# A change to a kernel

A Trainium2 kernel in raw Bass. Each change is traced through the code before it is run; then its result is given, and at the end why.

## The inputs

From the reference program:

~~~python
kernel_name = 'mk_gnn_resnorm_d2_gnn_r8_3cdf98'
~~~

The reference program's inputs, by name, type and shape:

~~~text
x: float32 [12500, 256]
src: int32 [200000]
dst: int32 [200000]
edge_type_64: int32 [200000]
L0_gnn_query_emb: float32 [256]
L0_gnn_Wq: float32 [256, 256]
L0_gnn_bq: float32 [256]
L0_gnn_Wk: float32 [256, 256]
L0_gnn_bk: float32 [256]
L0_gnn_Wv: float32 [256, 256]
L0_gnn_bv: float32 [256]
L0_gnn_rel_w: float32 [64, 64]
L0_gnn_Wo: float32 [256, 256]
L0_gnn_bo: float32 [256]
L0_gnn_gamma: float32 [256]
L0_gnn_beta: float32 [256]
L1_gnn_W1: float32 [256, 256]
L1_gnn_b1: float32 [256]
L1_gnn_W2: float32 [256, 256]
L1_gnn_b2: float32 [256]
L1_gnn_wa1: float32 [256]
L1_gnn_ba1: float32 [1]
L1_gnn_wa2: float32 [256]
L1_gnn_ba2: float32 [1]
~~~

## The kernel

This version passes the check below. Parts that the changes do not touch are left out, as marked.

~~~python
import concourse.bass as bass
from concourse import mybir
from contextlib import ExitStack
fp32 = mybir.dt.float32
bf16 = mybir.dt.bfloat16
i32 = mybir.dt.int32
ALU = mybir.AluOpType
ACT = mybir.ActivationFunctionType
AX = mybir.AxisListType
P = 128
N = 12500
E = 200000
D = 256
H = 4
DH = D // H
# ... lines 16 to 19 left out
U = 4
# ... lines 21 to 23 left out
RING = 6
G = -(-(T + NB - 1) // TURN) * V
QUARTER = G // 4
S = G * U
BANKS = -(-S // 512)
C = S // P
AW = D + H
# ... lines 31 to 86 left out
def skewed(eng, stages, step=None):
    deepest = max(lag for lag, _ in stages)
# ... lines 89 to 112 left out
def gnn_kernel(nc, x, src, dst, edge_type, query, wq, bq, wk, bk, wv, bv, rel_w, wo, bo, gamma, beta,
               w1, b1, w2, b2, wa1, ba1, wa2, ba2, out):
    with ExitStack() as ctx:
        def sb(name, shape, dt=fp32):
            return ctx.enter_context(nc.sbuf_tensor(name, shape, dt))
# ... lines 118 to 125 left out
        t["node_tab"] = sb("node_tab", [P, NB * AW])
        t["ident"] = sb("ident", [P, P])
# ... lines 128 to 137 left out
        t["score"] = sb("score", [P, S * H])
# ... lines 139 to 148 left out
def project_and_sort(nc, t, query, wq, bq, wk, bk, wv, bv):
    x, tab, ident, ones = t["x"], t["node_tab"], t["ident"], t["ones"]
    with ExitStack() as ctx:
        def sb(name, shape, dt=fp32):
            return ctx.enter_context(nc.sbuf_tensor(name, shape, dt))
        def sem(name):
            return ctx.enter_context(nc.semaphore(name))
# ... lines 156 to 169 left out
        ps_xt = ctx.enter_context(nc.psum_tensor("ps_xt", [P, 2, P], fp32))
        ps_q = ctx.enter_context(nc.psum_tensor("ps_q", [P, D], fp32))
        ps_kv = [ctx.enter_context(nc.psum_tensor(f"ps_kv{u}", [P, 2 * D], fp32)) for u in range(2)]
        ps_flip = ctx.enter_context(nc.psum_tensor("ps_flip", [P, 4, 512], fp32))
# ... lines 174 to 192 left out
        def _(sp):
# ... lines 194 to 221 left out
        def _(pool):
# ... lines 223 to 226 left out
            for m, base in ((t["ident"], 0.0), (t["ident_h"], 0.0), (ones, 1.0)):
                step(nc.gpsimd.memset(m[:, :], base))
            for m in (t["ident"], t["ident_h"]):
# ... lines 230 to 251 left out
        def _(act):
# ... lines 253 to 260 left out
            def evacuate(b, u):
# ... lines 262 to 264 left out
                nc.scalar.activation(tab[:, bass.ds(b * AW, D)], ps_q[:, :], ACT.Copy, scale=float(DH) ** -0.5)\
# ... lines 266 to 279 left out
        def _(pe):
# ... lines 281 to 283 left out
            def transpose(b, u):
                pe.wait_ge(x_loaded[u], (b - u) * 8 + 16)
                for c in range(2):
                    last = nc.tensor.transpose(ps_xt[:, c, :], x_in[u][:, c * P:(c + 1) * P], ident[:, :])
                last.then_inc(xt_ready, 1)
            def body(b, u):
# ... lines 290 to 294 left out
                for o, (lo, hi) in ((ps_kv[u][:, :], (D, 3 * D)), (ps_q[:, :], (0, D))):
# ... lines 296 to 302 left out
            def flip(r):
                for bank in range(4):
                    pe.wait_ge(to_flip, 4 * r + bank + 1)
                    for c in range(4):
                        col = bank * 4 + c
                        last = nc.tensor.transpose(ps_flip[:, bank, c * P:(c + 1) * P],
                                                   keys[flip_from[r]][:, col * P:(col + 1) * P].bitcast(fp32), ident[:, :])
# ... lines 310 to 312 left out
        def _(dve):
# ... lines 314 to 322 left out
            step(dve.tensor_scalar(sign[:, 0:7], pbit[:, 0:7], -2.0, 1.0, ALU.mult, ALU.add))
# ... lines 324 to 372 left out
def build_steps(nc, t):
    with ExitStack() as ctx:
        def sb(name, shape, dt=fp32):
            return ctx.enter_context(nc.sbuf_tensor(name, shape, dt))
        def sem(name):
            return ctx.enter_context(nc.semaphore(name))
        names = (("dst", "src", "edge_type"), ("key",))
        raw = {n: t["score"][:, k * S:(k + 1) * S].bitcast(i32).rearrange("q (c e) -> q c e", e=P)
# ... lines 381 to 389 left out
        before = t["local1"][:, :].bitcast(bf16).rearrange("q (c k s) -> q c k s", k=2, s=P)
        hit = sb("hit", [P, C, 2, P])
        ps_tile = ctx.enter_context(nc.psum_tensor("ps_tile", [P, BANKS * 4, P], fp32))
        ps_val = [ctx.enter_context(nc.psum_tensor(f"ps_val{k}", [P, 4, P], fp32)) for k in range(BANKS)]
# ... lines 394 to 405 left out
        def _(sp):
# ... lines 407 to 417 left out
        def _(pool):
# ... lines 419 to 429 left out
        def _(act):
# ... lines 431 to 440 left out
        def _(dve):
# ... lines 442 to 444 left out
            def find_ends(layer):
                step(dve.tensor_scalar(last_block[:, :], node[layer][:, :, P - 1], 7, None, ALU.logical_shift_right))
                step(dve.tensor_scalar(tile_end[:, :, 1], last_block[:, :], partition[:, 0:1], None, ALU.add))
                step(dve.tensor_scalar(tile_end[:, 1:C, 0], tile_end[:, 0:C - 1, 1], -float(P), None, ALU.add))
                dve.tensor_tensor(before.rearrange("q c k s -> q (c k) s"), t["iota"][:, :].unsqueeze(1).broadcast_to([P, 2 * C, P]),
                                  tile_end[:, :, :].rearrange("q c k -> q (c k)").unsqueeze(2).broadcast_to([P, 2 * C, P]), ALU.is_gt)\
                    .then_inc(before_ready, 1)
                step(dve.tensor_copy(node[layer][:, :, :].bitcast(fp32), node[layer][:, :, :]))
            def find_hits(layer):
# ... lines 454 to 459 left out
                step(dve.tensor_tensor(block_row[:, :, :], iota_p[:, :].unsqueeze(1).broadcast_to([P, C, P]), ps_tile[:, 0:C, :],
                                       ALU.subtract))
                dve.sem_inc(tile_left, 1)
            def find_places(layer):
                for n, (l, v, chunks) in enumerate(fills):
                    if l == layer and v == 0:
                        dve.wait_ge(val_ready, n + 1)
                        dve.scalar_tensor_tensor(t[f"local{layer}"][:, chunks[0] * P:(chunks[-1] + 1) * P].rearrange("p (c s) -> p c s", s=P),
                                                 block_row[:, chunks[0]:chunks[-1] + 1, :], -float(P),
                                                 ps_val[n % BANKS][:, 0:len(chunks), :], ALU.mult, ALU.add).then_inc(val_left[n % BANKS], 1)
# ... lines 470 to 472 left out
                    step(dve.tensor_copy(t[f"places{layer}"][32 * quarter:32 * quarter + 1, :],
                                         row[32 * quarter:32 * quarter + 1, quarter * S // 4:(quarter + 1) * S // 4]))
            find_ends(0)
            step(dve.tensor_scalar(node[1][:, :, :], raw["key"][:, :, :], NODE_BITS, NODE_MASK,
                                   ALU.logical_shift_right, ALU.bitwise_and))
            find_hits(0)
            step(dve.tensor_scalar(raw["key"][:, :, :], raw["key"][:, :, :], NODE_MASK, None, ALU.bitwise_and))
            step(dve.tensor_copy(raw["key"][:, :, :].bitcast(fp32), raw["key"][:, :, :]))
            find_ends(1)
            find_places(0)
            store_places(0)
            step(dve.tensor_scalar(t["what"][:, 0, :], t["local0"][:, :], -1.0, float(P), ALU.max, ALU.min))
            find_hits(1)
            store_places(1)
            find_places(1)
        @block.tensor
        def _(pe):
            for layer in range(2):
                pe.wait_ge(before_ready, layer + 1)
                if layer:
                    pe.wait_ge(tile_left, 1)
                for j in range(BANKS):
                    chunks = range(j * 4, min(C, j * 4 + 4))
                    for k in range(2):
                        last = nc.tensor.matmul(ps_tile[:, chunks[0]:chunks[-1] + 1, :], t["ones_h"][:, :],
                                                before[:, chunks[0]:chunks[-1] + 1, k, :], start=(k == 0), stop=(k == 1))
                last.then_inc(tile_ready, 1)
                pe.wait_ge(hit_ready, layer + 1)
                if layer == 0:
                    pe.wait_ge(far_ready, 2)
                for n, (l, v, chunks) in enumerate(fills):
                    if l == layer:
                        if n >= BANKS:
                            pe.wait_ge(val_left[n % BANKS], n // BANKS)
                        for c in chunks:
                            near = [c - 1, c] if c else [c]
                            for a in near:
                                last = nc.tensor.matmul(ps_val[n % BANKS][:, c - chunks[0], :], arrays[layer][v][:, a, :].bitcast(fp32),
                                                        hit[:, c, a - c + 1, :], start=(a == near[0]), stop=(a == c))
                        last.then_inc(val_ready, 1)
def edge_scores(nc, t, rel_w):
    with ExitStack() as ctx:
        def sb(name, shape, dt=fp32):
            return ctx.enter_context(nc.sbuf_tensor(name, shape, dt))
        def pb(name, shape, dt=fp32):
            return ctx.enter_context(nc.psum_tensor(name, shape, dt))
        def sem(name):
            return ctx.enter_context(nc.semaphore(name))
        rel_in = sb("rel_in", [R, DH])
        rel_02 = sb("rel_02", [R, DH])
        rows = [sb(f"s_rows{u}", [P, U, D]) for u in range(RING)]
        prod = sb("prod", [P, U, D])
        what = t["what"]
        minus_p = sb("minus_p", [P, 1])
        apart = [sb(f"apart{u}", [P, 2, U, P], bf16) for u in range(2)]
        hot = [sb(f"hot{u}", [P, 2, U, P]) for u in range(2)]
        ps_what = [pb(f"ps_what{u}", [P, 2, U, P], bf16) for u in range(2)]
        ps_q = [pb(f"ps_q{u}", [P, U, D]) for u in range(2)]
        ps_rel = [pb(f"ps_rel{u}", [P, U, DH]) for u in range(2)]
        weights_in, rel_ready = sem("rel_in_sem"), sem("rel_ready")
        rows_in, rows_used = [sem(f"s_rows_in{u}") for u in range(RING)], sem("s_rows_used")
        minus_ready, turned, apart_ready, hot_ready = (sem(f"s_{n}") for n in ("minus_ready", "turned", "apart_ready", "hot_ready"))
        picked, picked_used, scored = sem("s_picked"), sem("s_picked_used"), sem("s_scored")
        block = ctx.enter_context(nc.Block())
        @block.sync
        def _(sp):
            sp.dma_start(rel_in[:, :], rel_w).then_inc(weights_in, 16)
        @block.gpsimd
        def _(pool):
            nc.gpsimd.iota(minus_p[:, :], [[1, 1]], base=0, channel_multiplier=-1,
                           allow_small_or_imprecise_dtypes=True).then_inc(minus_ready, 1)
            for g in range(G):
                if g >= RING:
                    pool.wait_ge(rows_used, g - RING + 1)
                for k in range(U):
                    pool.indirect_dma_start(out=rows[g % RING][:, k, :], out_offset=None, in_=t["k_rows"],
                                            in_offset=bass.IndirectOffsetOnAxis(ap=t["other0"][:, g * U + k:g * U + k + 1], axis=0))\
                        .then_inc(rows_in[g % RING], 16)
        @block.scalar
        def _(act):
            act.wait_ge(weights_in, 16)
            nc.scalar.mul(rel_02[:, :], rel_in[:, :], 0.2).then_inc(rel_ready, 1)
            act.wait_ge(minus_ready, 1)
            for g in range(G):
                act.wait_ge(turned, g + 1)
                nc.scalar.activation(apart[g % 2][:, :, :, :], ps_what[g % 2][:, :, :, :], ACT.Abs,
                                     bias=minus_p[:, 0:1]).then_inc(apart_ready, 1)
                act.wait_ge(apart_ready, g + 1)
                if g >= 2:
                    act.wait_ge(picked, g - 1)
                nc.scalar.activation(hot[g % 2][:, :, :, :], apart[g % 2][:, :, :, :], ACT.Relu,
                                     scale=-1.0, bias=t["ones"][:, 0:1]).then_inc(hot_ready, 1)
        @block.vector
        def _(dve):
            for g in range(G):
                by_head = rows[g % RING][:, :, :].rearrange("p k (h d) -> p k h d", h=H)
                dve.wait_ge(picked, g + 1)
                dve.wait_ge(rows_in[g % RING], 16 * U * (g // RING + 1))
                if g:
                    dve.wait_ge(scored, g)
                dve.tensor_tensor(prod[:, :, :].rearrange("p k (h d) -> p k h d", h=H), by_head,
                                  ps_rel[g % 2][:, :, :].unsqueeze(2).broadcast_to([P, U, H, DH]), ALU.add).then_inc(rows_used, 1)
                dve.wait_ge(rows_used, g + 1)
                dve.tensor_tensor(prod[:, :, :], prod[:, :, :], ps_q[g % 2][:, :, :], ALU.mult).then_inc(picked_used, 1)
                dve.wait_ge(picked_used, g + 1)
                dve.tensor_reduce(t["score"][:, g * U * H:(g + 1) * U * H],
                                  prod[:, :, :].rearrange("p k (h d) -> p (k h) d", h=H), AX.X, ALU.add).then_inc(scored, 1)
            dve.wait_ge(scored, G)
        @block.tensor
        def _(pe):
            def spread(g):
                if g >= 2:
                    pe.wait_ge(apart_ready, g - 1)
                for n in range(2):
                    for k in range(U):
                        number = what[:, n, g * U + k:g * U + k + 1].broadcast_to([P, P])
                        last = nc.tensor.transpose(ps_what[g % 2][:, n, k, :], number, t["ident_h"][:, :])
                last.then_inc(turned, 1)
            pe.wait_ge(rel_ready, 1)
            spread(0)
            for g in range(G):
                blocks = blocks_of(nc, pe, t["places0"], g)
                if g + 1 < G:
                    spread(g + 1)
                pe.wait_ge(hot_ready, g + 1)
                if g >= 2:
                    pe.wait_ge(picked_used, g - 1)
                for k in range(U):
                    nc.tensor.matmul(ps_rel[g % 2][:, k, :], hot[g % 2][0:R, 1, k, :], rel_02[:, :], start=True, stop=True)
                for k in range(U):
                    last = nc.tensor.matmul(ps_q[g % 2][:, k, :], hot[g % 2][:, 0, k, :],
                                            t["node_tab"][:, bass.ds(blocks[k] * AW, D)], start=True, stop=True)
                last.then_inc(picked, 1)
def softmax_numerators(nc, t):
    with ExitStack() as ctx:
        def sb(name, shape, dt=fp32):
            return ctx.enter_context(nc.sbuf_tensor(name, shape, dt))
        def sem(name):
            return ctx.enter_context(nc.semaphore(name))
        W = S * H
        tab = t["node_tab"]
        y, fwd, bwd = tab[:, 0:W], tab[:, W:2 * W], tab[:, 2 * W:3 * W]
        loc, valid, pen = (tab[:, 3 * W + k * S:3 * W + (k + 1) * S] for k in range(3))
        score = t["score"]
        def by_edge(v):
            return v.rearrange("q (c e) -> q c e", e=P)
        def by_head(v):
            return v.rearrange("q (c h e) -> q c h e", h=H, e=P)
        def all_heads(v):
            return by_edge(v).unsqueeze(2).broadcast_to([P, C, H, P])
        restart = sb("restart", [P, W + 1])
        differs = by_edge(fwd[:, 0:S])
        ends = sb("ends", [P, 4, C, H])
        rows = [score[0:H, k * S:(k + 1) * S] for k in range(4)]
        cont = sb("cont", [H, S + 1])
        reach = t["rel"][0:H, :]
        carry = [v[0:H, :] for v in (valid, pen)]
        ps_y = [ctx.enter_context(nc.psum_tensor(f"ps_y{u}", [P, H, P], fp32)) for u in range(2)]
        ps_rows = ctx.enter_context(nc.psum_tensor("ps_rows", [P, 4 * 512], fp32))
        ps_carry = ctx.enter_context(nc.psum_tensor("ps_carry", [P, 2, C, H], fp32))
        y_turned, y_copied, loc_turned, loc_copied = sem("y_turned"), sem("y_copied"), sem("loc_turned"), sem("loc_copied")
        ends_ready, ends_turned, ends_copied = sem("ends_ready"), sem("ends_turned"), sem("ends_copied")
        carry_ready, carry_turned = sem("carry_ready"), sem("carry_turned")
        less_max, w_turned, w_copied = sem("less_max"), sem("w_turned"), sem("w_copied")
        dve_step, differs_ready, restart_ready = sem("dve_step4"), sem("differs_ready"), sem("restart_ready")
        block = ctx.enter_context(nc.Block())
        @block.tensor
        def _(pe):
            ident = t["ident"]
            for c in range(C):
                last = nc.tensor.transpose(ps_rows[:, c * P:(c + 1) * P], t["local0"][:, c * P:(c + 1) * P], ident[:, :])
            last.then_inc(loc_turned, 1)
            for c in range(C):
                if c >= 2:
                    pe.wait_ge(y_copied, c - 1)
                s = score[:, c * P * H:(c + 1) * P * H].rearrange("p (s h) -> p h s", h=H)
                for h in range(H):
                    last = nc.tensor.transpose(ps_y[c % 2][:, h, :], s[:, h, :], ident[:, :])
                last.then_inc(y_turned, 1)
            pe.wait_ge(ends_ready, 1)
            pe.wait_ge(loc_copied, 1)
            for k in range(4):
                if k:
                    pe.wait_ge(ends_copied, k)
                for c in range(C):
                    last = nc.tensor.transpose(ps_rows[0:H, c * P:(c + 1) * P], ends[:, k, c, :], ident[:, :])
                last.then_inc(ends_turned, 1)
            pe.wait_ge(carry_ready, 1)
            for k in range(2):
                for c in range(C):
                    last = nc.tensor.transpose(ps_carry[:, k, c, :], carry[k][:, c * P:(c + 1) * P], ident[0:H, 0:H])
            last.then_inc(carry_turned, 1)
            for c in range(C):
# ... lines 666 to 668 left out
                for h in range(H):
                    last = nc.tensor.transpose(ps_y[c % 2][:, h, :], by_head(y)[:, c, h, :], ident[:, :])
                last.then_inc(w_turned, 1)
        @block.gpsimd
        def _(pool):
# ... lines 674 to 676 left out
        def _(act):
# ... lines 678 to 683 left out
            nc.scalar.activation(by_head(restart[:, 0:W])[:, :, :, 1:P], differs[:, :, 1:P].unsqueeze(2).broadcast_to([P, C, H, P - 1]),
# ... lines 685 to 688 left out
            for c in range(C):
                act.wait_ge(w_turned, c + 1)
                nc.scalar.activation(score[:, c * P * H:(c + 1) * P * H].rearrange("p (s h) -> p h s", h=H), ps_y[c % 2][:, :, :],
# ... lines 692 to 694 left out
        def _(dve):
# ... lines 696 to 705 left out
            step(dve.tensor_tensor(by_head(y), by_head(y), all_heads(pen), ALU.add))
            dve.wait_ge(restart_ready, 1)
            step(dve.tensor_tensor_scan(fwd, restart[:, 0:W], y, LOWEST, ALU.add, ALU.max))
            step(dve.tensor_tensor_scan(bwd[:, ::-1], restart[:, W:0:-1], y[:, ::-1], LOWEST, ALU.add, ALU.max))
            step(dve.tensor_copy(ends[:, 0, :, :], by_head(fwd)[:, :, :, P - 1]))
            step(dve.tensor_copy(ends[:, 1, :, :], by_head(bwd)[:, :, :, 0]))
            for k, edge, none in ((2, P - 1, 2.0), (3, 0, 1.0)):
                shape = [P, C, H]
                at = by_edge(loc)[:, :, edge:edge + 1].broadcast_to(shape)
                step(dve.tensor_scalar(ends[:, k, :, :], at, none, None, ALU.add))
                step(dve.tensor_tensor(ends[:, k, :, :], ends[:, k, :, :], by_edge(valid)[:, :, edge:edge + 1].broadcast_to(shape), ALU.mult))
# ... lines 717 to 723 left out
            for k, shift in ((0, 0), (1, 1)):
                step(dve.tensor_tensor(reach[:, :], first_node[:, :], cont[:, shift:shift + S], ALU.mult))
                step(dve.tensor_scalar(reach[:, :], reach[:, :], 1.0, -LOWEST, ALU.subtract, ALU.mult))
                if k == 0:
                    step(dve.tensor_tensor_scan(leave_end[:, :], reach[:, :], leave_end[:, :], LOWEST, ALU.add, ALU.max))
                else:
                    step(dve.tensor_tensor_scan(leave_start[:, ::-1], reach[:, ::-1], leave_start[:, ::-1], LOWEST, ALU.add, ALU.max))
# ... lines 731 to 733 left out
            step(dve.tensor_tensor(carry[0][:, 1:S], leave_end[:, 0:S - 1], cont[:, 1:S], ALU.add))
            step(dve.tensor_tensor(carry[1][:, 0:S - 1], leave_start[:, 1:S], cont[:, 1:S], ALU.add))
# ... lines 736 to 740 left out
            step(dve.tensor_tensor_scan(fwd, restart[:, 0:W], y, LOWEST, ALU.add, ALU.max))
            step(dve.tensor_tensor_scan(bwd[:, ::-1], restart[:, W:0:-1], y[:, ::-1], LOWEST, ALU.add, ALU.max))
# ... lines 743 to 750 left out
def aggregate(nc, t):
    with ExitStack() as ctx:
        def sb(name, shape, dt=fp32):
            return ctx.enter_context(nc.sbuf_tensor(name, shape, dt))
        def sem(name):
            return ctx.enter_context(nc.semaphore(name))
        tab = t["node_tab"]
        rows = [sb(f"a_rows{u}", [P, U, D]) for u in range(RING)]
        hot = [sb(f"a_hot{u}", [P, U, P]) for u in range(2)]
        terms = [sb(f"a_terms{u}", [P, U, AW]) for u in range(2)]
        ps_sum = [ctx.enter_context(nc.psum_tensor(f"ps_sum{u}", [P, U, 512], fp32)) for u in range(2)]
        rows_in, rows_used = [sem(f"a_rows_in{u}") for u in range(RING)], sem("a_rows_used")
        hot_ready, weights_ready, summed, added = sem("a_hot_ready"), sem("a_weights_ready"), sem("a_summed"), sem("a_added")
        cleared = sem("a_cleared")
        block = ctx.enter_context(nc.Block())
        @block.gpsimd
        def _(pool):
            for g in range(G):
                if g >= RING:
                    pool.wait_ge(rows_used, g - RING + 1)
                for k in range(U):
                    pool.indirect_dma_start(out=rows[g % RING][:, k, :], out_offset=None, in_=t["v_rows"],
                                            in_offset=bass.IndirectOffsetOnAxis(ap=t["other0"][:, g * U + k:g * U + k + 1], axis=0))\
                        .then_inc(rows_in[g % RING], 16)
        @block.scalar
        def _(act):
            for g in range(G):
                if g >= 2:
                    act.wait_ge(summed, g - 1)
                nc.scalar.copy(terms[g % 2][:, :, D:AW],
                               t["score"][:, g * U * H:(g + 1) * U * H].rearrange("p (k h) -> p k h", h=H))\
                    .then_inc(weights_ready, 1)
        @block.vector
        def _(dve):
            def weigh(g):
                if g >= 2:
                    dve.wait_ge(summed, g - 1)
                local = t["local0"][:, g * U:(g + 1) * U].unsqueeze(2).broadcast_to([P, U, P])
                dve.tensor_tensor(hot[g % 2][:, :, :], t["iota"][:, :].unsqueeze(1).broadcast_to([P, U, P]), local, ALU.is_equal)\
                    .then_inc(hot_ready, 1)
                dve.wait_ge(rows_in[g % RING], 16 * U * (g // RING + 1))
                weight = t["score"][:, g * U * H:(g + 1) * U * H].rearrange("p (k h) -> p k h", h=H)
                dve.tensor_tensor(terms[g % 2][:, :, 0:D].rearrange("p k (h d) -> p k h d", h=H),
                                  rows[g % RING][:, :, :].rearrange("p k (h d) -> p k h d", h=H),
                                  weight.unsqueeze(3).broadcast_to([P, U, H, DH]), ALU.mult).then_inc(rows_used, 1)
            def add(g):
                blocks = blocks_of(nc, dve, t["places0"], g)
                dve.wait_ge(summed, g + 1)
                for k in range(U):
                    acc = tab[:, bass.ds(blocks[k] * AW, AW)]
                    if g * U + k:
                        dve.wait_ge(added, g * U + k)
                    dve.tensor_tensor(acc, acc, ps_sum[g % 2][:, k, 0:AW], ALU.add).then_inc(added, 1)
            dve.memset(tab[:, 0:S * H], 0.0).then_inc(cleared, 1)
            dve.wait_ge(cleared, 1)
            for g in range(G):
                if g >= LAG:
                    add(g - LAG)
                weigh(g)
            for g in range(G - LAG, G):
                add(g)
            dve.wait_ge(added, G * U)
        @block.tensor
        def _(pe):
            for g in range(G):
                pe.wait_ge(hot_ready, g + 1)
                pe.wait_ge(weights_ready, g + 1)
                pe.wait_ge(rows_used, g + 1)
                if g >= 2:
                    pe.wait_ge(added, (g - 1) * U)
                for k in range(U):
                    last = nc.tensor.matmul(ps_sum[g % 2][:, k, 0:AW], hot[g % 2][:, k, :], terms[g % 2][:, k, :],
                                            start=True, stop=True)
                last.then_inc(summed, 1)
def update_nodes(nc, t, wo, bo, gamma, beta, w1, b1, w2, b2, wa1, ba1, wa2, ba2):
    with ExitStack() as ctx:
        def sb(name, shape, dt=fp32):
            return ctx.enter_context(nc.sbuf_tensor(name, shape, dt))
        def ring(name, shape):
            return [sb(f"{name}{u}", shape) for u in range(4)]
        def pb(name, shape):
            return ctx.enter_context(nc.psum_tensor(name, shape, fp32))
        def sem(name):
            return ctx.enter_context(nc.semaphore(name))
        tab, ident, ones_h = t["node_tab"], t["ident"], t["ones_h"]
        w_o, w_12 = sb("w_o", [P, 2, D]), sb("w_12", [P, 2, 2 * D])
        wide = {n: sb(f"wide_{n}", [P, D]) for n in ("gamma", "beta", "wa1", "wa2")}
        ba = sb("ba", [P, 2])
        b_row, b_rest = (t["rel"][0:3 * D // P, P * k:P * (k + 1)] for k in range(2))
        b_part = [t["local0"][0:3 * D // P, :].bitcast(bf16)[:, P * k:P * (k + 1)] for k in range(3)]
        b_parts = sb("b_parts6", [3, 3 * D], bf16)
        x_in, v_in, xj = ring("n_x", [P, D]), ring("n_v", [P, D]), ring("n_xj", [P, XW])
        msg, y, z, x1 = ([t["score"][:, (4 * k + u) * D:(4 * k + u + 1) * D] for u in range(4)] for k in range(4))
        msg_t, x1_t = ring("n_msg_t", [P, 2, P]), ring("n_x1_t", [P, 2, P])
        h02, small = ring("n_h02", [P, 2 * D]), ring("n_small", [P, 48])
        junk, eps, zero = sb("junk", [P, D]), sb("n_eps", [P, 1]), sb("n_zero", [P, 1])
        ps_t = [pb(f"ps_t{k}", [P, 2, P]) for k in range(2)]
        ps_o = [pb(f"ps_o{k}", [P, D]) for k in range(2)]
        ps_h = [pb(f"ps_h{k}", [P, 2 * D]) for k in range(2)]
        weights_in, v_loaded, x_loaded = sem("n_weights_in"), [sem(f"n_v_loaded{u}") for u in range(4)], [sem(f"n_x_loaded{u}") for u in range(4)]
        msg_ready, msg_turned, msg_t_ready, o_ready = sem("msg_ready"), sem("msg_turned"), sem("msg_t_ready"), sem("o_ready")
        var_ready, std_ready, scale_ready, normed = ([sem(f"{n}{k}") for k in range(2)] for n in ("var_ready", "std_ready", "scale_ready", "normed"))
        z_ready, x1_turned, x1_t_ready, h_ready = sem("z_ready"), sem("x1_turned"), sem("x1_t_ready"), sem("h_ready")
        h02_ready, xj_ready, pads_set = sem("h02_ready"), sem("xj_ready"), sem("xj_pads_set")
        x1_stored, xj_stored = [sem(f"x1_stored{u}") for u in range(4)], [sem(f"xj_stored{u}") for u in range(4)]
        dve_step, pool_step = sem("dve_step6"), sem("pool_step6")
        dve_turn, b_parts_in = sem("n_turn"), sem("n_b_parts_in")
        block = ctx.enter_context(nc.Block())
        @block.sync
        def _(sp):
            sp.dma_start(w_o[:, :, :], wo.rearrange("(c p) n -> p c n", p=P)).then_inc(weights_in, 16)
            for k, (w, b) in enumerate(((w1, b1), (w2, b2))):
                sp.dma_start(w_12[:, :, k * D:(k + 1) * D], w.rearrange("(c p) n -> p c n", p=P)).then_inc(weights_in, 16)
                sp.dma_start(b_row[2 * k + 2:2 * k + 4, :], b.rearrange("(a n) -> a n", n=P)).then_inc(weights_in, 16)
            sp.dma_start(b_row[0:2, :], bo.rearrange("(a n) -> a n", n=P)).then_inc(weights_in, 16)
            for n, a in (("gamma", gamma), ("beta", beta), ("wa1", wa1), ("wa2", wa2)):
                sp.dma_start(wide[n][:, :], a.partition_broadcast(P)).then_inc(weights_in, 16)
            for k, a in enumerate((ba1, ba2)):
                sp.dma_start(ba[:, k:k + 1], a.partition_broadcast(P)).then_inc(weights_in, 16)
            def load_v(b, s):
                if not early(b, 4):
                    sp.wait_ge(msg_ready, b - 3)
                r = rows_of(b)
                sp.dma_start(v_in[s][0:r, :], t["v_rows"][bass.ds(b * P, r), :]).then_inc(v_loaded[s], 16)
            def load_x(b, s):
                if not early(b, 4):
                    sp.wait_ge(z_ready, b - 3)
                r = rows_of(b)
                sp.dma_start(x_in[s][0:r, :], t["x"][bass.ds(b * P, r), :]).then_inc(x_loaded[s], 16)
            def store_x1(b, s):
                r = rows_of(b)
# ... lines 882 to 893 left out
        def _(pool):
# ... lines 895 to 903 left out
            def affine(b, s):
                pool.wait_ge(normed[0], b + 1)
                step(nc.gpsimd.tensor_tensor(z[s][:, :], y[s][:, :], wide["gamma"][:, :], ALU.mult))
                step(nc.gpsimd.tensor_tensor(z[s][:, :], z[s][:, :], wide["beta"][:, :], ALU.add))
                nc.gpsimd.tensor_tensor(z[s][:, :], z[s][:, :], x_in[s][:, :], ALU.add).then_inc(z_ready, 1)
            skewed(pool, [(4, affine)], step)
        @block.scalar
        def _(act):
# ... lines 912 to 937 left out
            def clear(b, s):
                nc.scalar.activation(tab[:, bass.ds(b * AW, D)], zero[:, 0:1].broadcast_to([P, D]), ACT.Copy)
            skewed(act, [(2, copy_msg_t), (2, clear), (4, sqrt(0)), (8, fifth), (4, normalise(0)), (6, copy_x1_t), (5, sqrt(1)), (5, normalise(1))])
        @block.tensor
        def _(pe):
            pe.wait_ge(weights_in, 12 * 16)
            pe.wait_ge(b_parts_in, 3 * 16)
            def turn_x1(b, s):
# ... lines 946 to 948 left out
                for c in range(2):
                    last = nc.tensor.transpose(ps_t[1][:, c, :], x1[s][:, c * P:(c + 1) * P], ident[:, :])
                last.then_inc(x1_turned, 1)
            def turn_msg(b, s):
# ... lines 953 to 955 left out
                for c in range(2):
                    last = nc.tensor.transpose(ps_t[0][:, c, :], msg[s][:, c * P:(c + 1) * P], ident[:, :])
# ... lines 958 to 974 left out
        def _(dve):
# ... lines 976 to 978 left out
            def stats(k):
                def f(b, s):
                    v, m = (y, z)[k][s], small[s]
                    if k == 0:
                        dve.wait_ge(o_ready, b + 1)
                        dve.wait_ge(x_loaded[s], (b - s) * 4 + 16 if not isinstance(b, int) else 16 * (b // 4 + 1))
                        step(dve.tensor_tensor(v[:, :], ps_o[s % 2][:, :], x_in[s][:, :], ALU.add))
                    else:
                        dve.wait_ge(z_ready, b + 1)
                    step(dve.bn_stats(m[:, 24:30], v[:, :]))
                    dve.sem_inc(dve_turn, 1)
                    dve.bn_aggr(m[:, 8 + 2 * k:10 + 2 * k], m[:, 24:30]).then_inc(var_ready[k], 1)
                return f
            def scale(k):
                def f(b, s):
                    m = small[s]
                    dve.wait_ge(std_ready[k], b + 1)
                    step(dve.reciprocal(m[:, 20 + 2 * k:21 + 2 * k], m[:, 16 + k:17 + k]))
                    dve.scalar_tensor_tensor(m[:, 21 + 2 * k:22 + 2 * k], m[:, 8 + 2 * k:9 + 2 * k], -1.0, m[:, 20 + 2 * k:21 + 2 * k],
                                             ALU.mult, ALU.mult).then_inc(scale_ready[k], 1)
                return f
            def message(b, s):
                m, acc = small[s], tab[:, bass.ds(b * AW, D)]
                den = tab[:, bass.ds(b * AW + D, H)]
                dve.wait_ge(v_loaded[s], (b - s) * 4 + 16 if not isinstance(b, int) else 16 * (b // 4 + 1))
                dve.tensor_scalar(m[:, 0:H], den, 0.0, None, ALU.is_equal)
                step(dve.tensor_scalar(m[:, H:2 * H], den, 0.5, None, ALU.max))
                step(dve.reciprocal(m[:, H:2 * H], m[:, H:2 * H]))
                step(dve.tensor_tensor(msg[s][:, :].rearrange("p (h d) -> p h d", h=H), acc.rearrange("p (h d) -> p h d", h=H),
                                       m[:, H:2 * H].unsqueeze(2).broadcast_to([P, H, DH]), ALU.mult))
                dve.scalar_tensor_tensor(msg[s][:, :], v_in[s][:, :], m[:, 0:1], msg[s][:, :], ALU.mult, ALU.add).then_inc(msg_ready, 1)
            def scores(b, s):
                dve.wait_ge(h02_ready, b + 1)
                if not early(b, 4):
                    dve.wait_ge(xj_stored[s], (b - s) * 4 if not isinstance(b, int) else 16 * (b // 4))
                dve.tensor_tensor(h02[s][:, 0:D], ps_h[s % 2][:, 0:D], h02[s][:, 0:D], ALU.max)
                step(dve.tensor_tensor(xj[s][:, 0:D], ps_h[s % 2][:, D:2 * D], h02[s][:, D:2 * D], ALU.max))
                dve.tensor_tensor_reduce(junk[:, :], h02[s][:, 0:D], wide["wa1"][:, :], 1.0, 0.0, ALU.mult, ALU.add, small[s][:, 32:33])
                step(dve.tensor_tensor_reduce(h02[s][:, D:2 * D], xj[s][:, 0:D], wide["wa2"][:, :], 1.0, 0.0, ALU.mult, ALU.add, small[s][:, 33:34]))
                dve.tensor_tensor(t["a1_tab"][:, bass.ds(b, 1)], small[s][:, 32:33], ba[:, 0:1], ALU.add)
                dve.tensor_tensor(xj[s][:, D:D + 1], small[s][:, 33:34], ba[:, 1:2], ALU.add).then_inc(xj_ready, 1)
            skewed(dve, [(4, stats(0)), (1, message), (4, scale(0)), (5, stats(1)), (8, scores), (5, scale(1))], step)
            dve.wait_ge(xj_ready, NB)
def attend(nc, t):
    with ExitStack() as ctx:
        def sb(name, shape, dt=fp32):
            return ctx.enter_context(nc.sbuf_tensor(name, shape, dt))
        def sem(name):
            return ctx.enter_context(nc.semaphore(name))
        tab = t["node_tab"]
        rows = [sb(f"t_rows{u}", [P, U, XW]) for u in range(RING)]
        hot = [sb(f"t_hot{u}", [P, U, P]) for u in range(4)]
        node_hot = [sb(f"t_node_hot{u}", [P, U, P]) for u in range(2)]
        hot_att = [sb(f"t_hot_att{u}", [P, U, P]) for u in range(2)]
        logit = [sb(f"t_logit{u}", [P, U]) for u in range(2)]
        att = [sb(f"t_att{u}", [P, U]) for u in range(2)]
        ps_hot = ctx.enter_context(nc.psum_tensor("ps_hot", [P, U, P], fp32))
        ps_a1 = [ctx.enter_context(nc.psum_tensor(f"ps_a1{u}", [P, U], fp32)) for u in range(2)]
        ps_sum = [ctx.enter_context(nc.psum_tensor(f"ps_xsum{u}", [P, U, D], fp32)) for u in range(2)]
        rows_in = [sem(f"t_rows_in{u}") for u in range(RING)]
        hot_ready, turned, turned_copied, a1_ready = sem("t_hot_ready"), sem("t_turned"), sem("t_turned_copied"), sem("t_a1_ready")
        logit_ready, att_ready, hot_att_ready, summed, added = sem("logit_ready"), sem("att_ready"), sem("hot_att_ready"), sem("t_summed"), sem("t_added")
        block = ctx.enter_context(nc.Block())
        @block.gpsimd
        def _(pool):
            for g in range(G):
                if g >= RING:
                    pool.wait_ge(summed, g - RING + 1)
                for k in range(U):
                    pool.indirect_dma_start(out=rows[g % RING][:, k, :], out_offset=None, in_=t["xj_rows"],
                                            in_offset=bass.IndirectOffsetOnAxis(ap=t["other1"][:, g * U + k:g * U + k + 1], axis=0))\
                        .then_inc(rows_in[g % RING], 16)
        @block.scalar
        def _(act):
            def weigh(g):
                act.wait_ge(logit_ready, g + 1)
                nc.scalar.activation(att[g % 2][:, :], logit[g % 2][:, :], ACT.Sigmoid).then_inc(att_ready, 1)
                act.wait_ge(att_ready, g + 1)
                if g >= 2:
                    act.wait_ge(summed, g - 1)
                for k in range(U):
                    last = nc.scalar.activation(hot_att[g % 2][:, k, :], hot[g % 4][:, k, :], ACT.Copy, scale=att[g % 2][:, k:k + 1])
                last.then_inc(hot_att_ready, 1)
            for g in range(G):
                act.wait_ge(turned, g + 1)
                if g >= 2:
                    act.wait_ge(a1_ready, g - 1)
                nc.scalar.copy(node_hot[g % 2][:, :, :], ps_hot[:, :, :]).then_inc(turned_copied, 1)
                if g:
                    weigh(g - 1)
            weigh(G - 1)
        @block.vector
        def _(dve):
            def encode(g):
                if g >= 4:
                    dve.wait_ge(hot_att_ready, g - 3)
                local = t["local1"][:, g * U:(g + 1) * U].unsqueeze(2).broadcast_to([P, U, P])
                dve.tensor_tensor(hot[g % 4][:, :, :], t["iota"][:, :].unsqueeze(1).broadcast_to([P, U, P]), local, ALU.is_equal)\
                    .then_inc(hot_ready, 1)
            def add_logits(g):
                dve.wait_ge(rows_in[g % RING], 16 * U * (g // RING + 1))
                dve.wait_ge(a1_ready, g + 1)
                dve.tensor_tensor(logit[g % 2][:, :], ps_a1[g % 2][:, :], rows[g % RING][:, :, D], ALU.add).then_inc(logit_ready, 1)
            def add(g):
                blocks = blocks_of(nc, dve, t["places1"], g)
                dve.wait_ge(summed, g + 1)
                for k in range(U):
                    acc = tab[:, bass.ds(blocks[k] * AW, D)]
                    if g * U + k:
                        dve.wait_ge(added, g * U + k)
                    dve.tensor_tensor(acc, acc, ps_sum[g % 2][:, k, :], ALU.add).then_inc(added, 1)
            encode(0)
            encode(1)
            for g in range(G):
                if g + 2 < G:
                    encode(g + 2)
                add_logits(g)
                if g >= LAG:
                    add(g - LAG)
            for g in range(G - LAG, G):
                add(g)
            dve.wait_ge(added, G * U)
        @block.tensor
        def _(pe):
            def turn_hot(g):
                pe.wait_ge(hot_ready, g + 1)
                if g:
                    pe.wait_ge(turned_copied, g)
                for k in range(U):
                    last = nc.tensor.transpose(ps_hot[:, k, :], hot[g % 4][:, k, :], t["ident"][:, :])
                last.then_inc(turned, 1)
            def sum_up(g):
                pe.wait_ge(hot_att_ready, g + 1)
                if g >= 2:
                    pe.wait_ge(added, (g - 1) * U)
                for k in range(U):
                    last = nc.tensor.matmul(ps_sum[g % 2][:, k, :], hot_att[g % 2][:, k, :], rows[g % RING][:, k, 0:D], start=True, stop=True)
                last.then_inc(summed, 1)
            turn_hot(0)
            for g in range(G):
                blocks = blocks_of(nc, pe, t["places1"], g)
                if g + 1 < G:
                    turn_hot(g + 1)
                pe.wait_ge(turned_copied, g + 1)
                if g >= 2:
                    pe.wait_ge(logit_ready, g - 1)
                for k in range(U):
                    last = nc.tensor.matmul(ps_a1[g % 2][:, k:k + 1], node_hot[g % 2][:, k, :],
                                            t["a1_tab"][:, bass.ds(blocks[k], 1)], start=True, stop=True)
                last.then_inc(a1_ready, 1)
                if g:
                    sum_up(g - 1)
            sum_up(G - 1)
def finish(nc, t):
    with ExitStack() as ctx:
        def ring(name, shape):
            return [ctx.enter_context(nc.sbuf_tensor(f"{name}{u}", shape, fp32)) for u in range(4)]
        def sem(name):
            return ctx.enter_context(nc.semaphore(name))
        tab = t["node_tab"]
        x1, y, small = ring("f_x1", [P, D]), ring("f_y", [P, D]), ring("f_small", [P, 16])
        eps, eps_set = ctx.enter_context(nc.sbuf_tensor("f_eps", [P, 1], fp32)), sem("f_eps_set")
        loaded, stored = [sem(f"f_loaded{u}") for u in range(4)], [sem(f"f_stored{u}") for u in range(4)]
        var_ready, std_ready, scale_ready, normed, dve_step = sem("f_var"), sem("f_std"), sem("f_scale"), sem("f_normed"), sem("f_dve_step")
        dve_turn = sem("f_turn")
        block = ctx.enter_context(nc.Block())
        @block.sync
        def _(sp):
            def load(b, s):
                if not early(b, 4):
                    sp.wait_ge(var_ready, b - 3)
                r = rows_of(b)
                sp.dma_start(x1[s][0:r, :], t["x1_rows"][bass.ds(b * P, r), :]).then_inc(loaded[s], 16)
            def store(b, s):
                r = rows_of(b)
                sp.wait_ge(normed, b + 1)
                sp.dma_start(t["out"][bass.ds(b * P, r), :], y[s][0:r, :]).then_inc(stored[s], 16)
            skewed(sp, [(0, load), (4, store)])
            for s in range(4):
                sp.wait_ge(stored[s], 16 * len(range(s, NB, 4)))
        @block.scalar
        def _(act):
            act.wait_ge(eps_set, 1)
            def sqrt(b, s):
                act.wait_ge(var_ready, b + 1)
                nc.scalar.activation(small[s][:, 8:9], small[s][:, 7:8], ACT.Sqrt, bias=eps[:, 0:1]).then_inc(std_ready, 1)
            def normalise(b, s):
                act.wait_ge(scale_ready, b + 1)
                nc.scalar.activation(y[s][:, :], y[s][:, :], ACT.Identity, scale=small[s][:, 9:10], bias=small[s][:, 10:11]).then_inc(normed, 1)
            skewed(act, [(3, normalise), (2, sqrt)])
        @block.vector
        def _(dve):
            dve.memset(eps[:, :], EPS).then_inc(eps_set, 1)
            step = Serial(dve, dve_step, 4 * 3)
            def stats(b, s):
                m = small[s]
                dve.wait_ge(loaded[s], (b - s) * 4 + 16 if not isinstance(b, int) else 16 * (b // 4 + 1))
                if not early(b, 4):
                    dve.wait_ge(stored[s], (b - s) * 4 if not isinstance(b, int) else 16 * (b // 4))
                step(dve.scalar_tensor_tensor(y[s][:, :], x1[s][:, :], 2.0, tab[:, bass.ds(b * AW, D)], ALU.mult, ALU.add))
                step(dve.bn_stats(m[:, 0:6], y[s][:, :]))
                dve.sem_inc(dve_turn, 1)
                dve.bn_aggr(m[:, 6:8], m[:, 0:6]).then_inc(var_ready, 1)
            def scale(b, s):
                m = small[s]
                dve.wait_ge(std_ready, b + 1)
                step(dve.reciprocal(m[:, 9:10], m[:, 8:9]))
                dve.scalar_tensor_tensor(m[:, 10:11], m[:, 6:7], -1.0, m[:, 9:10], ALU.mult, ALU.mult).then_inc(scale_ready, 1)
            skewed(dve, [(2, stats), (3, scale)], step)
# ... lines 1188 to 1204 left out
~~~

## The check

Each version is built for the chip and then run in the instruction-level simulator with its race detector on. The run must end, and the outputs must be finite and agree with the reference within bounds. A version can fail by a data race, a semaphore race, a deadlock, NaN or inf, wrong values, a read of memory that it has not written, or a refusal by the build. The simulator fills memory that was never written with NaN and refuses most reads of bytes that still belong to an earlier tile.

## Change 1, to the kernel above

~~~diff
--- before.py
+++ after.py
@@ -528,7 +528,7 @@
         hot = [sb(f"hot{u}", [P, 2, U, P]) for u in range(2)]
         ps_what = [pb(f"ps_what{u}", [P, 2, U, P], bf16) for u in range(2)]
         ps_q = [pb(f"ps_q{u}", [P, U, D]) for u in range(2)]
-        ps_rel = [pb(f"ps_rel{u}", [P, U, DH]) for u in range(2)]
+        ps_rel = [pb(f"ps_rel{u}", [P, 2 * U, DH]) for u in range(2)]
         weights_in, rel_ready = sem("rel_in_sem"), sem("rel_ready")
         rows_in, rows_used = [sem(f"s_rows_in{u}") for u in range(RING)], sem("s_rows_used")
         minus_ready, turned, apart_ready, hot_ready = (sem(f"s_{n}") for n in ("minus_ready", "turned", "apart_ready", "hot_ready"))
@@ -571,7 +571,7 @@
                 if g:
                     dve.wait_ge(scored, g)
                 dve.tensor_tensor(prod[:, :, :].rearrange("p k (h d) -> p k h d", h=H), by_head,
-                                  ps_rel[g % 2][:, :, :].unsqueeze(2).broadcast_to([P, U, H, DH]), ALU.add).then_inc(rows_used, 1)
+                                  ps_rel[g % 2][:, 0:U, :].unsqueeze(2).broadcast_to([P, U, H, DH]), ALU.add).then_inc(rows_used, 1)
                 dve.wait_ge(rows_used, g + 1)
                 dve.tensor_tensor(prod[:, :, :], prod[:, :, :], ps_q[g % 2][:, :, :], ALU.mult).then_inc(picked_used, 1)
                 dve.wait_ge(picked_used, g + 1)
@@ -603,6 +603,8 @@
                     last = nc.tensor.matmul(ps_q[g % 2][:, k, :], hot[g % 2][:, 0, k, :],
                                             t["node_tab"][:, bass.ds(blocks[k] * AW, D)], start=True, stop=True)
                 last.then_inc(picked, 1)
+                for _ in range(3):
+                    nc.tensor.matmul(ps_rel[g % 2][:, U:2 * U, :], t["ident"][:, :], t["node_tab"][:, 0:D], start=True, stop=True)
 def softmax_numerators(nc, t):
     with ExitStack() as ctx:
         def sb(name, shape, dt=fp32):
@@ -822,6 +824,8 @@
                     last = nc.tensor.matmul(ps_sum[g % 2][:, k, 0:AW], hot[g % 2][:, k, :], terms[g % 2][:, k, :],
                                             start=True, stop=True)
                 last.then_inc(summed, 1)
+                for k in range(6):
+                    nc.tensor.matmul(ps_sum[g % 2][:, k % U, AW:512], t["ident"][:, :], t["score"][:, 0:512 - AW], start=True, stop=True)
 def update_nodes(nc, t, wo, bo, gamma, beta, w1, b1, w2, b2, wa1, ba1, wa2, ba2):
     with ExitStack() as ctx:
         def sb(name, shape, dt=fp32):
@@ -1035,6 +1039,7 @@
         ps_hot = ctx.enter_context(nc.psum_tensor("ps_hot", [P, U, P], fp32))
         ps_a1 = [ctx.enter_context(nc.psum_tensor(f"ps_a1{u}", [P, U], fp32)) for u in range(2)]
         ps_sum = [ctx.enter_context(nc.psum_tensor(f"ps_xsum{u}", [P, U, D], fp32)) for u in range(2)]
+        ps_idle = ctx.enter_context(nc.psum_tensor("ps_xidle", [P, D], fp32))
         rows_in = [sem(f"t_rows_in{u}") for u in range(RING)]
         hot_ready, turned, turned_copied, a1_ready = sem("t_hot_ready"), sem("t_turned"), sem("t_turned_copied"), sem("t_a1_ready")
         logit_ready, att_ready, hot_att_ready, summed, added = sem("logit_ready"), sem("att_ready"), sem("hot_att_ready"), sem("t_summed"), sem("t_added")
@@ -1128,6 +1133,8 @@
                 last.then_inc(a1_ready, 1)
                 if g:
                     sum_up(g - 1)
+                for _ in range(2):
+                    nc.tensor.matmul(ps_idle[:, :], t["ident"][:, :], t["score"][:, 0:D], start=True, stop=True)
             sum_up(G - 1)
 def finish(nc, t):
     with ExitStack() as ctx:
~~~

### Trace

1. Hunks in order.
 - `ps_rel` grows from `[P, U, DH]` to `[P, 2 * U, DH]` fp32, two copies.
 - The DVE add now reads `ps_rel[g % 2][:, 0:U, :]`.
 - PE in `edge_scores` gains three matmuls per group into `ps_rel[g % 2][:, U:2 * U, :]`, reading `ident` and `node_tab[:, 0:D]`.
 - PE in `aggregate` gains six matmuls per group into `ps_sum[g % 2][:, k % U, AW:512]`, reading `ident` and `score[:, 0:512 - AW]`.
 - `attend` gains `ps_idle` `[P, D]` and two matmuls per group into it, reading `score[:, 0:D]`.
 No semaphore is added.

2. Space. In `edge_scores`, `ps_what` takes 2·4·128·2 = 2048 B, twice (2 banks). `ps_q` takes 4·256·4 = 4096 B, twice (4 banks). `ps_rel` takes 8·64·4 = 2048 B, twice (2 banks). The total is 16384 B, exactly 8 banks. In `attend`, with each tensor rounded up to a bank, `ps_hot` takes 1, `ps_a1` 2, `ps_sum` 4 and `ps_idle` 1, which is 8. Both fit.

3. Shapes and operands. The `edge_scores` filler has K = 128, M = 128 and moving width 256; its output `[P, 4, 64]` also has 256 columns, at bytes 1024 to 2047 of one bank. The `aggregate` filler has AW = 260 and 512 − 260 = 252 columns, bytes 1040 to 2047 of bank `k % U`, with k = 0..5 giving slots 0,1,2,3,0,1. The `attend` filler has 256 columns. All operands are fp32 in SBUF and every output fits one bank.

4. Are the operands written? `node_tab[:, 0:D]` receives the query projection, through `tab[:, bass.ds(b * AW, D)]` at b = 0. `score` gets the softmax weights before `aggregate`, by `nc.scalar.activation(score[...]...)` from `ps_y`. In `update_nodes`, `msg[0]` is `score[:, 0:D]` and is written over all partitions. The printed engine code of `edge_scores`, `aggregate` and `attend` does not write these operands while the filler reads them. No unwritten read appears.

5. Does `start=True` in the filler destroy useful sums? It clears written-bits across the bank, but not the data. Each real matmul here is a complete group with `start=True, stop=True`, so none accumulates later on those bits. The values in columns 0:U and 0:AW survive.

6. Is the filler ordered with the DVE reader in `edge_scores`? At g = 0, the last `ps_q` matmul carries `last.then_inc(picked, 1)`, so picked = 1. PE immediately issues three matmuls into `ps_rel[0]`, upper half. DVE passes `dve.wait_ge(picked, g + 1)` with 1 and, once its rows are in, reads `ps_rel[0][:, 0:U, :]`. Nothing after `picked` holds PE back, and nothing makes DVE wait for the three fillers. At g = 5 the same holds with picked = 6 and bank `ps_rel[1]`. At g = G − 1 it holds as well. PE's next wait on the reader, `picked_used >= g - 1`, comes after the fillers.

7. Do disjoint columns make that harmless? Bytes 0 to 1023 and 1024 to 2047 do not overlap, but they form a single 2 KiB bank across all four quadrants. The Trainium skill, under "PSUM bank collisions raise a hardware error", states that a TensorE write and a VectorE read on one bank × quadrant collide even at disjoint columns, with wrong read data, and must be guarded by semaphore per bank. The question stays open for every g. Late row gathers may delay DVE, but that is timing, not an order.

8. `aggregate`. At g = 0, `summed` reaches 1, then fillers write banks 0 to 3 of `ps_sum[0]`. `add(0)` waits only `dve.wait_ge(summed, g + 1)` and reads `ps_sum[0][:, k, 0:AW]`, in the same banks. `LAG` is not shown; the lag places `add` later in DVE's stream, yet each `weigh` depends on no filler completion. For the final groups, `add(G - 1)` can follow `summed = G` directly while the six fillers run. This is the same unordered bank sharing.

9. `attend`. `ps_idle` has no reader and its own bank under bank rounding, and only PE writes it. It does not meet any DVE or ACT access. That hunk is clean.

10. Can the fillers hang anything? They wait on nothing and increment nothing, so semaphore counts stay as they were. The finite arithmetic result is unchanged at byte level.

11. Weighing. The first fault met is in `edge_scores`: a PE write and a DVE read of one `ps_rel` bank with no order, from g = 0 on; `aggregate` repeats it. The expected failure is a PSUM bank conflict. The remaining doubt is whether the detector compares banks or only bytes; by bytes alone the version would pass.

Verdict before the run: it fails with a data race (chance of passing: 30 in 100).

### Result

The version failed with a data race.

~~~text
PsumBankConflict: PSUM bank conflict (core 0): DVE READ(ps_rel0) and the earlier PE WRITE(ps_rel0) both use PSUM bank 6, partitions 0-31, and nothing orders them: the earlier instruction is PE instruction #1176 and engine DVE is only synchronized with PE instructions through #1173.
Prior Instruction I-13307 :  PE Matmult out=[dt.float32@ps_rel0_set+256:[[512, 128], [1, 256]]] in=[dt.float32@node_tab_set:[[25480, 128], [1, 256]], dt.float32@ident_set:[[128, 128], [1, 128]]] start_tensor_calc=True stop_tensor_calc=True tile_size=(128, 128) tile_position=(0, 0) 
Current Instruction I-9918 : DVE TensorTensor wait:S[s_rows_in0]>=64 out=[dt.float32@prod_set:[[1024, 128], [1, 1024]]] in=[dt.float32@s_rows0_set:[[1024, 128], [1, 1024]], dt.float32@ps_rel0_set:[[512, 128], [64, 4], [0, 4], [1, 64]]] op=AluOpType.add  update:S[s_rows_used]++1
~~~

## Trying a fix

Step 6 found it: PE #1176 is the third filler, at `ps_rel0_set+256`, while DVE is synchronized only through #1173, which carries `picked`. Step 8's `summed` has the same slip. Each repair must put the count on the last filler, since all eight banks are taken.

~~~diff
--- before.py
+++ after.py
@@ -603,7 +603,7 @@
                     last = nc.tensor.matmul(ps_q[g % 2][:, k, :], hot[g % 2][:, 0, k, :],
                                             t["node_tab"][:, bass.ds(blocks[k] * AW, D)], start=True, stop=True)
+                for _ in range(3):
+                    last = nc.tensor.matmul(ps_rel[g % 2][:, U:2 * U, :], t["ident"][:, :], t["node_tab"][:, 0:D], start=True, stop=True)
                 last.then_inc(picked, 1)
-                for _ in range(3):
-                    nc.tensor.matmul(ps_rel[g % 2][:, U:2 * U, :], t["ident"][:, :], t["node_tab"][:, 0:D], start=True, stop=True)
 def softmax_numerators(nc, t):
     with ExitStack() as ctx:
@@ -824,7 +824,7 @@
                     last = nc.tensor.matmul(ps_sum[g % 2][:, k, 0:AW], hot[g % 2][:, k, :], terms[g % 2][:, k, :],
                                             start=True, stop=True)
+                for k in range(6):
+                    last = nc.tensor.matmul(ps_sum[g % 2][:, k % U, AW:512], t["ident"][:, :], t["score"][:, 0:512 - AW], start=True, stop=True)
                 last.then_inc(summed, 1)
-                for k in range(6):
-                    nc.tensor.matmul(ps_sum[g % 2][:, k % U, AW:512], t["ident"][:, :], t["score"][:, 0:512 - AW], start=True, stop=True)
 def update_nodes(nc, t, wo, bo, gamma, beta, w1, b1, w2, b2, wa1, ba1, wa2, ba2):
     with ExitStack() as ctx:
~~~

DVE now passes `picked` or `summed` only after the fillers. Two groups later PE waits for `picked_used >= g - 1` or `added >= (g - 1) * U` before it writes those banks again. Counts and space stay as they were. `ps_idle` has no reader. The remaining risk is a second fault in `attend` or in a left-out part, which looks small. Chance of passing: 90 in 100.

The patched version passed the check.

The run confirms that the check accepts both moves together; the `summed` move was not run alone, and the patched version was not run on a chip. The patch cures the fault and keeps every filler. It gives up the overlap of a group's fillers with DVE's reads of that group's results; they may still run beside its reads of the other buffer. "Each repair must put the count on the last filler" is too strong: fillers issued after the wait on `picked_used` or `added` and before the real matmuls would also do.

## Why change 1 failed

The deciding rule is in the message and in the Trainium skill's section on bank collisions: accesses by two engines to one bank and quadrant need an order, whatever the columns. Before the change, PE's last write to the bank in a group stood before the increment that DVE waits for.

A run on a chip could go wrong: by the same section, overlapping accesses raise `PSUM_COLLISION` and return wrong read data. Whether they overlap depends on timing.

The trace in hindsight. Steps 6 and 7 decided it, and the recounts of banks, bytes and columns hold. One claim goes too far: step 8 says "`add(0)` waits only `dve.wait_ge(summed, g + 1)`". The DVE stream also carries `weigh`'s waits, so step 8's "each `weigh` depends on no filler completion" is false as well: `weigh(g)` waits, from g = 2 on, for `summed` at g − 1, which covers the fillers through group g − 3. With the left-out `LAG` at 4, `weigh(3)` would already have waited for `summed` at 2, which covers group 0's fillers. The tail is firm on the printed lines whatever `LAG` is: nothing orders `add(G - 1)`, after `summed = G`, with the last group's fillers. That second fault was not run by itself; the patched version lacks it, its fillers standing before the increment of `summed`. Step 11's doubt about banks or bytes is settled: the check compares banks.

To carry over. When matmuls are added to a PSUM bank and quadrant that another engine reads, check that each is ordered against every read there: after the wait for the reads already made, and before the increment that the next read waits for. Unused columns of that bank give no protection.
